# A change to a kernel

A Trainium2 kernel in raw Bass. Each change is traced through the code before it is run; then its result is given, and at the end why.

## The inputs

From the reference program:

~~~python
kernel_name = 'mk_xattn_ffn_d1_seqx_r8_51f745'
~~~

The reference program's inputs, by name, type and shape:

~~~text
x: float32 [8, 128, 512]
ctx_4096: float32 [8, 128, 512]
L0_xattn_Wq: float32 [512, 4096]
L0_xattn_bq: float32 [4096]
L0_xattn_Wkv: float32 [512, 2048]
L0_xattn_bkv: float32 [2048]
L0_xattn_Wo: float32 [4096, 512]
L0_xattn_bo: float32 [512]
L0_ffn_W_base: float32 [512, 512]
L0_ffn_b_base: float32 [512]
L0_ffn_lora_A: float32 [16, 8, 512]
L0_ffn_lora_B: float32 [16, 512, 8]
L0_ffn_router_W: float32 [16, 512]
L0_ffn_router_b: float32 [16]
L0_ffn_domain_prior: float32 [16]
L0_ffn_active: int32 [4]
~~~

## The kernel

This version passes the check below. Parts that the changes do not touch are left out, as marked.

~~~python
from contextlib import ExitStack
import concourse.bass as bass
from concourse import mybir
F32 = mybir.dt.float32
F32R = mybir.dt.float32r
I32 = mybir.dt.int32
ALU = mybir.AluOpType
ACT = mybir.ActivationFunctionType
AX_X = mybir.AxisListType.X
P = 128
B = 8
HID = 512
C = HID // P
G = 8
H = 4
UNITS = G * B
HALF = B // 2 * P
E_TOT, E_ACT, RANK = 16, 4, 8
ER, JR = E_TOT * RANK, E_ACT * RANK
STACK = 3 * JR
# ... lines 21 to 30 left out
JOB_BANK = [n % 4 for n in range(EARLY_JOBS)] + [2, 3, 2, 3]
# ... lines 32 to 36 left out
FIRST_ORDER = [("a", 1), ("b", 1), ("a", 2), ("b", 2), ("a", 6), ("b", 6), ("a", 7), ("b", 7),
# ... lines 38 to 43 left out
NQ = len(FIRST_ORDER)
# ... lines 45 to 51 left out
BLK = P // 4
# ... lines 53 to 56 left out
X_GROUP, Y_GROUP = 8, 6
# ... lines 58 to 69 left out
def build(nc, x, ctx_t, wq, wk, wv, wo, bq, bk, bv, bo, w_base, b_base, lora_a, lora_b,
          router_w, router_b, prior, active, out):
    stack = ExitStack()
    with stack:
        def sb(name, shape, dt=F32, within=stack):
            return within.enter_context(nc.sbuf_tensor(name, shape, dt))
        def ps(name, shape):
            return stack.enter_context(nc.psum_tensor(name, shape, F32))
        def sem(name):
            return stack.enter_context(nc.semaphore(name))
# ... lines 80 to 84 left out
        ident = sb("ident", [P, P])
        bias_q = sb("bias_q", [P, G * H])
        bias_k = sb("bias_k", [P, G])
        bias_v = sb("bias_v", [P, G])
# ... lines 89 to 97 left out
        act_i = sb("act_i", [P, E_ACT], I32)
        act_f = sb("act_f", [P, E_ACT])
        act_neg = sb("act_neg", [P, E_ACT])
        iota_i = sb("iota_i", [P, RANK], I32)
# ... lines 102 to 108 stand in the diff
        log_prior = sb("log_prior", [P, E_ACT])
        gate_bias = sb("gate_bias", [P, E_ACT])
        az = sb("az", [P, C, JR + E_ACT])
        gates = sb("gates", [P, 4, E_ACT])
        g_max, g_sum, g_inv = (sb(n, [P, 1]) for n in ("g_max", "g_sum", "g_inv"))
        za = sb("za", [P, 3, E_ACT, RANK])
        za_stack = sb("za_stack", [STACK + 2, P], F32R)
# ... lines 116 to 118 left out
        raw_q = sb("raw_q", [P, H, C, P])
        sum_q = sb("sum_q", [P, 2, 4, 2, P])
        with ExitStack() as first:
            ctx_hi = sb("ctx_hi", [P, C, B * P], F32R, first)
            ctx_lo = sb("ctx_lo", [P, C, B * P], F32R, first)
            wk_hi = sb("wk_hi", [P, 2, C, P], F32R, first)
            wk_lo = sb("wk_lo", [P, 2, C, P], F32R, first)
            raw_k = sb("raw_k", [P, 2, C, P], within=first)
            kst = sb("kst", [P, 2, HALF], within=first)
            x_32 = sb("x_32", [P, C, 4, C, BLK], within=first)
            xt_raw = sb("xt_raw", [P, C, 4, C, BLK], within=first)
            xt_sum = sb("xt_sum", [P, 4, 2, P], within=first)
            raw_v = sb("raw_v", [P, C, HID], within=first)
            wv_hi = sb("wv_hi", [P, C, HID], F32R, first)
            wv_lo = sb("wv_lo", [P, C, HID], F32R, first)
            vst = sb("vst", [P, 3, HID], within=first)
            kst_third = sb("kst_third", [P, HALF], within=first)
# ... lines 136 to 154 left out
        v_hi_even = sb("v_hi_even", [P, B, P], F32R)
        v_lo_even = sb("v_lo_even", [P, B, P], F32R)
        q_two_even = sb("q_two_even", [P, H, HALF])
        q_two, k_t = [q_two_even, q_two_odd], [k_even, k_odd]
        v_hi, v_lo = [v_hi_even, v_hi_odd], [v_lo_even, v_lo_odd]
        wb_raw = sum_q[:, :, :, :, :].rearrange("p i k c n -> p (i k c n)").rearrange("p (c n) -> p c n", c=C)
        wide = HALF_W + JR + E_ACT
        wa_hi, wa_lo = [xn[:, 0:3, :, :].rearrange("p k c n -> p (k c n)")[:, 0:C * 2 * wide].rearrange(
            "p (c k n) -> p c k n", c=C, k=2) for xn in (xn_hi, xn_lo)]
        x2_hi = [xn_hi[:, 3 + i, 0, :].rearrange("p (c n) -> p c n", c=C) for i in range(2)]
        x2_lo = [xn_lo[:, 3 + i, 0, :].rearrange("p (c n) -> p c n", c=C) for i in range(2)]
# ... lines 166 to 178 stand in the diff
        norm_x = raw_q[:, H - 1, :, :].rearrange("p c n -> p (c n)")
        x_kept = nc.dram_tensor("x_kept", (2, P, C, 4 * P), F32, kind="Internal").ap()
        pt_kept = nc.dram_tensor("pt_kept", (2, P, H, P), F32, kind="Internal").ap()
        score_ps = ps("score_ps", [P, 2, H * P])
        att_ps = ps("att_ps", [P, H * P])
        out_ps = ps("out_ps", [P, HID])
        qx_ps = ps("qx_ps", [P, 2, HALF])
# ... lines 186 to 192 stand in the diff
        rawk_in = [sem(f"rawk_in{i}") for i in range(2)]
        rawq_in = [sem(f"rawq_in{h}") for h in range(H)]
        rawo_in = [sem(f"rawo_in{h}") for h in range(H)]
# ... lines 196 to 212 left out
        prior_picked, prior_logged, gate_bias_done = (sem(n) for n in (
            "prior_picked", "prior_logged", "gate_bias_done"))
        bo_added = sem("bo_added")
        sum_step, wq_hi_done, wq_lo_done = sem("sum_step"), sem("wq_hi_done"), sem("wq_lo_done")
        q_done, qx_stored, qy_stored = sem("q_done"), sem("qx_stored"), sem("qy_stored")
# ... lines 218 to 222 left out
        attended, othi_stored, otlo_stored = sem("attended"), sem("othi_stored"), sem("otlo_stored")
        projected, y_added = sem("projected"), sem("y_added")
        wo_hi_done, wo_lo_done = sem("wo_hi_done"), sem("wo_lo_done")
        az_done, az_stored, bsel_done, bsel_hi, bsel_stored = (sem(n) for n in (
            "az_done", "az_stored", "bsel_done", "bsel_hi", "bsel_stored"))
# ... lines 228 to 234 stand in the diff
        block = stack.enter_context(nc.Block())
        def job_freed(bank, before=len(JOBS)):
            kind, m = JOBS[max(n for n in range(before) if JOB_BANK[n] == bank)]
# ... lines 238 to 242 left out
        def k_spills(i, jobs=2 * G):
            return 16 * [k_buffer(m) for m in range(jobs)].count(i)
# ... lines 245 to 251 left out
        def pt_early(t):
            return t != 1 and t <= LAST + 1
        def output_parts(u):
# ... lines 255 to 257 left out
            if u in (LAST - 3, LAST - 1):
                return [(G - 1, h) for h in ((0, 1) if u == LAST - 3 else (2, 3))]
            if w == B - 1 and 0 <= g < G - 2:
                return [(g + 1, 0), (g + 1, 1)]
            if w == 0 and 1 <= g < G - 1:
# ... lines 263 to 291 left out
        LAST = UNITS - B
        BASE_PARTS = {LAST - 2: (0, 1), LAST - 1: (2, 3)}
        @block.sync
        def _(sp):
# ... lines 296 to 317 left out
            def load_q(g, h):
                if g:
                    sp.wait_ge(wq_lo_done, NQ * (g - 1) + 1 + ORDER[g - 1].index(("a" if h < 2 else "b", 4)))
                    sp.wait_ge(sum_step, 8 * (g - 1) + (4 if h < 2 else 8))
                sp.dma_start(raw_q[:, h, :, :], wq[H * g + h, :, :, :]).then_inc(rawq_in[h], 16)
# ... lines 323 to 332 left out
            def load_values(g):
                for i in range(3):
                    sp.wait_ge(v_spilled[i], v_spills(i, B * (g // H + 1)))
                if g >= 2:
                    sp.wait_ge(attended, B * (g - 1))
                sp.dma_start(v_lo[g % 2][:, :, :].bitcast(F32), v_kept[g, :, :, :]).then_inc(v_in[g % 2], 16)
            def swap_x(i):
                sp.wait_ge(x_turned, 4 * i + 4)
                for a in range(H):
                    rows = slice(a * BLK, (a + 1) * BLK)
                    sp.dma_start(x_kept[i, :, a, :].rearrange("(c j) x -> j c x", c=H),
                                 x_32[rows, :, :, :, :].rearrange("j c r k i -> j c (r k i)")).then_inc(x_out, 16)
# ... lines 345 to 350 left out
            def swap_blocks(t):
                kept = pt_kept[t % 2, :, :, :]
                sp.wait_ge(turned, t + 1)
                for a in range(H):
                    rows = slice(a * BLK, (a + 1) * BLK)
                    sp.dma_start(kept[:, a, :].rearrange("(c j) x -> j c x", c=H),
                                 turned_32[rows, :, :, :].rearrange("j c h i -> j c (h i)")).then_inc(pt_out, 16)
# ... lines 358 to 368 left out
            sp.dma_start(act_i[:, :], active.to_broadcast([P, E_ACT])).then_inc(small_in, 16)
            sp.dma_start(prior_in[:, 0:1], prior).then_inc(small_in, 16)
            sp.dma_start(prior_in[:, 1:2], router_b).then_inc(small_in, 16)
            sp.dma_start(bias_q[:, :], bq).then_inc(small_in, 16)
            sp.dma_start(bias_k[:, :], bk).then_inc(small_in, 16)
            sp.dma_start(bias_v[:, :], bv).then_inc(small_in, 16)
# ... lines 375 to 410 left out
            for u in range(FIRST_SLOT, UNITS):
# ... lines 412 to 415 left out
                if w == 0 and 1 <= g < G - 1:
                    load_values(g + 1)
                if w == 1 and 0 <= g < G - 1:
                    load_o(g + 1, 0)
                    load_o(g + 1, 1)
                if w == 2 and g + 2 < G:
                    load_q(g + 2, 0)
                    load_q(g + 2, 1)
                if w == 3 and g + 2 < G:
                    load_q(g + 2, 2)
                    load_q(g + 2, 3)
                if w == 4 and 0 <= g < G - 1:
                    load_o(g + 1, 2)
                    load_o(g + 1, 3)
                if w == 5 and 0 <= g < G - 2:
                    load_k(g + 2)
                if u == 0:
# ... lines 433 to 435 left out
                    sp.dma_start(bo_all[:, :], bo.to_broadcast([P, HID])).then_inc(bo_in, 16)
                if u == 1:
                    load_values(1)
                if u == LAST - 4:
                    sp.wait_ge(wq_lo_done, NQ * G)
                    sp.dma_start(base_all[BIAS_ROWS, :], b_base.to_broadcast([2, HID])).then_inc(base_in, 16)
                    sp.dma_start(wb_raw, w_base.rearrange("c p n -> p c n")).then_inc(wb_in, 16)
                if unit(u + 3):
# ... lines 444 to 453 stand in the diff
            sp.wait_ge(out_stored, 16 * B)
        @block.gpsimd
        def _(pool):
            nc.gpsimd.memset(ident[:, :], 0.0).then_inc(const_done, 1)
# ... lines 458 to 460 left out
            nc.gpsimd.iota(iota_i[:, :], pattern=[[1, RANK]], base=0, channel_multiplier=-1).then_inc(const_done, 1)
            pool.wait_ge(const_done, 5)
            nc.gpsimd.affine_select(out=ident[:, :], in_=ident[:, :], compare_op=ALU.not_equal, fill=1.0,
                                    base=0, pattern=[[-1, P]], channel_multiplier=1).then_inc(ident_done, 1)
            def minus(dst, a, b):
                return nc.gpsimd.tensor_tensor(dst, a, b, ALU.subtract)
            def ctx_low(b):
                pool.wait_ge(ctx_hi_done, b + 1)
                cols = slice(b * P, (b + 1) * P)
                minus(ctx_lo[:, :, cols], ctx_raw[:, b, :, :], ctx_hi[:, :, cols].bitcast(F32)).then_inc(ctx_lo_late, 1)
            def low_k(g):
                pool.wait_ge(wk_hi_done, g + 1)
                minus(wk_lo[:, g % 2, :, :], raw_k[:, g % 2, :, :], wk_hi[:, g % 2, :, :].bitcast(F32)).then_inc(wk_lo_done, 1)
            def low_v(c):
                pool.wait_ge(wv_hi_done, C + c + 1)
                minus(wv_lo[:, c, :], raw_v[:, c, :], wv_hi[:, c, :].bitcast(F32)).then_inc(wv_lo_second, 1)
            def add_bo(b):
                if b == 0:
                    pool.wait_ge(bo_in, 16)
                pool.wait_ge(y_added, b + 1)
                nc.gpsimd.tensor_tensor(y[:, b, :], y[:, b, :], bo_all[:, :], ALU.add).then_inc(bo_added, 1)
            def power(first, count, seen):
                var = mean_rstd[:, first:first + count, 1]
                pool.wait_ge(eps_added, seen)
                nc.gpsimd.tensor_tensor(var, var, minus_half[:, 0:count], ALU.pow).then_inc(rstd_done, 1)
            def x_low(i):
                cols = slice(i * P, (i + 1) * P)
                pool.wait_ge(xhi_stored, 3 * i + 1)
                for k in range(2):
                    ins = minus(blocks_of(xn_lo[:, k, :, cols]), xt[2 * i][:, 2 * k:2 * k + 2, :, :],
                                blocks_of(xn_hi[:, k, :, cols].bitcast(F32)))
                ins.then_inc(xlo_stored, 1)
                pool.wait_ge(xhi_stored, 3 * i + 2)
                minus(blocks_of(xn_lo[:, 6, :, cols]), xt[2 * i + 1][:, 2:4, :, :],
                      blocks_of(xn_hi[:, 6, :, cols].bitcast(F32))).then_inc(xlo_stored, 1)
                pool.wait_ge(xhi_stored, 3 * i + 3)
                minus(xn_lo[:, 2:6, :, cols], xt_sum[:, :, :, :], xn_hi[:, 2:6, :, cols].bitcast(F32)).then_inc(xlo_stored, 1)
            def sums(g, pair):
# ... lines 499 to 501 left out
                at = 8 * g + 4 * i
                for h in range(2):
                    pool.wait_ge(rawq_in[2 * i + h], 16 * (g + 1))
                if g:
                    pool.wait_ge(wq_lo_done, NQ * (g - 1) + ORDER[g - 1].index((pair, 3)) + 1)
                nc.gpsimd.tensor_tensor(s[0], two[:, 0:2, :], two[:, 2:4, :], ALU.add).then_inc(sum_step, 1)
                minus(s[2], one[:, 0:2, :], two[:, 0:2, :]).then_inc(sum_step, 1)
                pool.wait_ge(sum_step, at + 1)
                minus(s[1], s[0], one[:, 0:2, :]).then_inc(sum_step, 1)
                pool.wait_ge(sum_step, at + 3)
                minus(s[3], one[:, 2:4, :], s[1]).then_inc(sum_step, 1)
            def low_q(n):
# ... lines 514 to 521 left out
                minus(wq_lo[:, n % RING, :, :], src, wq_hi[:, n % RING, :, :].bitcast(F32)).then_inc(wq_lo_done, 1)
            def low_o(g, h):
                pool.wait_ge(wo_hi_done, H * g + h + 1)
                hi, lo = output_homes(g, h)
                minus(lo, raw_o[:, h, :], hi.bitcast(F32)).then_inc(wo_lo_done, 1)
# ... lines 527 to 550 left out
            def x2_low(b):
                pool.wait_ge(x2hi_stored, b + 1)
                minus(x2_lo[b % 2], x2_t, x2_hi[b % 2].bitcast(F32)).then_inc(x2lo_stored, 1)
            def base_low_part(c):
# ... lines 555 to 563 stand in the diff
                      ).then_inc(az_lo_done, 1)
            def values_low(g):
                pool.wait_ge(v_hi_done, g + 1)
                minus(v_lo[g % 2][:, :, :], v_lo[g % 2][:, :, :].bitcast(F32), v_hi[g % 2][:, :, :].bitcast(F32)
                      ).then_inc(v_lo_done, 1)
            def pt_low(t):
                pool.wait_ge(pthi_stored, t + 1)
                minus(heads(pt_lo[:, :]), by_head(pt_raw[:, t % 2, :, :, :]), heads(pt_hi[:, :]).bitcast(F32)
                      ).then_inc(ptlo_stored, 1)
            for u in ALL_SLOTS:
# ... lines 574 to 579 left out
                for g_, i in slot_products(u):
                    n = NQ * g_ + i + RING
                    if n < NQ * G:
# ... lines 583 to 592 stand in the diff
                elif row:
                    x2_low(row)
                if LAST + 1 < u < UNITS:
                    power(u - LAST - 1, 1, 4 + u - LAST)
                if unit(u + 2) and u >= LAST:
                    pt_low(u + 2)
                if u == LAST:
# ... lines 600 to 606 left out
        def _(act):
            def copy(dst, src):
                return nc.scalar.activation(dst, src, ACT.Copy)
            def split_ctx(b):
                act.wait_ge(ctx_in[b], 16)
                copy(ctx_hi[:, :, b * P:(b + 1) * P], ctx_raw[:, b, :, :]).then_inc(ctx_hi_done, 1)
            def high_v(s, c):
# ... lines 614 to 616 left out
                copy(wv_hi[:, c, :], raw_v[:, c, :]).then_inc(wv_hi_done, 1)
            def high_k(g):
# ... lines 619 to 621 left out
                copy(wk_hi[:, g % 2, :, :], raw_k[:, g % 2, :, :]).then_inc(wk_hi_done, 1)
            def store_v(m):
# ... lines 624 to 626 left out
                copy(vst[:, m % 3, :], job_ps[JOB_BANK[JOB_AT[("v", m)]]]).then_inc(v_stored, 1)
# ... lines 628 to 634 left out
            def values_high(g):
                act.wait_ge(v_in[g % 2], 16 * (g // 2 + 1))
                if g >= 2:
                    act.wait_ge(attended, B * (g - 1))
                copy(v_hi[g % 2][:, :, :], v_lo[g % 2][:, :, :].bitcast(F32)).then_inc(v_hi_done, 1)
            def split_x(i):
                cols = slice(i * P, (i + 1) * P)
                act.wait_ge(xt_in, 16 * (i // 2 + 1))
                for k in range(2):
                    ins = copy(blocks_of(xn_hi[:, k, :, cols]), xt[2 * i][:, 2 * k:2 * k + 2, :, :])
                ins.then_inc(xhi_stored, 1)
                copy(blocks_of(xn_hi[:, 6, :, cols]), xt[2 * i + 1][:, 2:4, :, :]).then_inc(xhi_stored, 1)
            def split_sums(i):
                act.wait_ge(xt_summed, 4 * i + 4)
                copy(xn_hi[:, 2:6, :, i * P:(i + 1) * P], xt_sum[:, :, :, :]).then_inc(xhi_stored, 1)
            def high_q(n):
# ... lines 651 to 661 left out
                copy(wq_hi[:, n % RING, :, :], src).then_inc(wq_hi_done, 1)
            def high_o(g, h):
                act.wait_ge(rawo_in[h], 16 * (g + 1))
                if g == 0:
                    act.wait_ge(k_done, 2 * G)
                elif g < G - 1:
                    act.wait_ge(projected, H * (B * g - 1) + h + 1)
                else:
                    act.wait_ge(q_done, NQ * g + ORDER[g].index(("b", last_o_read[h])) + 1)
                copy(output_homes(g, h)[0], raw_o[:, h, :]).then_inc(wo_hi_done, 1)
            def store_qx(g, i):
# ... lines 673 to 681 left out
                act.wait_ge(q_done, NQ * g + i + 1)
# ... lines 683 to 694 left out
            def store_pt(t):
                act.wait_ge(pt_in[t % 2], 16 * (t // 2 + 1))
                if t:
                    act.wait_ge(attended, t)
                copy(heads(pt_hi[:, :]), by_head(pt_raw[:, t % 2, :, :, :])).then_inc(pthi_stored, 1)
            def store_ot(t):
                act.wait_ge(attended, t + 1)
# ... lines 702 to 724 left out
            act.wait_ge(small_in, 6 * 16)
# ... lines 726 to 745 left out
            def turn_x2(b):
# ... lines 747 to 753 left out
                src = qx_ps[:, 0, :].rearrange("p (c n) -> p c n", c=C)
                copy(x2_t, src).then_inc(x2t_stored, 1)
                copy(x2_hi[b % 2], src).then_inc(x2hi_stored, 1)
# ... lines 757 to 760 left out
            def base_high_part(c):
                act.wait_ge(wb_in, 16)
                act.wait_ge(q_done, NQ * (G - 1) + ORDER[G - 1].index(("b", 5 if c == C - 1 else 2)) + 1)
                copy(wa_hi[:, c, :, 0:HALF_W], wb_raw[:, c, :].rearrange("p (k n) -> p k n", k=2)
                     ).then_inc(wb_hi_done, 1)
            def store_zat(b):
                act.wait_ge(za_turned, b + 1)
                copy(za_stack[0:STACK, :], za_ps(b)).then_inc(za_hi, 1)
            for u in ALL_SLOTS:
                row, done = ffn_batches(u)
                g, w = divmod(u, B)
                if unit(u + 1) and pt_early(u + 1):
                    store_pt(u + 1)
                if done is not None:
# ... lines 775 to 788 stand in the diff
                        high_o(o_group, h)
# ... lines 790 to 798 stand in the diff
                    for o_group, h in parts[2:]:
                        high_o(o_group, h)
                elif w:
# ... lines 802 to 810 left out
                if u == LAST + 1:
# ... lines 812 to 814 left out
                for g_, i in slot_products(u):
                    if NQ * g_ + i + RING < NQ * G:
                        high_q(NQ * g_ + i + RING)
                for c in BASE_PARTS.get(u, ()):
                    base_high_part(c)
                if u == LAST - 3:
                    act.wait_ge(base_in, 16)
                    act.wait_ge(q_done, NQ * (G - 1) + ORDER[G - 1].index(("b", 4)) + 1)
                    copy(b_stack[BIAS_ROWS, :], base_all[BIAS_ROWS, :]).then_inc(bsel_hi, 1)
                    copy(za_stack[BIAS_ROWS, :], ones[BIAS_ROWS, :]).then_inc(bsel_hi, 1)
# ... lines 825 to 836 left out
        def _(dve):
            def selectors():
                dve.wait_ge(small_in, 6 * 16)
                nc.vector.tensor_scalar(bias_q[:, :], bias_q[:, :], SCALE, None, ALU.mult).then_inc(bias_done, 1)
                nc.vector.tensor_copy(act_f[:, :], act_i[:, :]).then_inc(sel_step, 1)
                dve.wait_ge(const_done, 5)
                nc.vector.tensor_copy(iota_f[:, :], iota_i[:, :]).then_inc(bias_done, 1)
                for i in range(2):
                    nc.vector.tensor_scalar(prior_rows[:, i, :], ones[0:E_TOT, :], prior_in[:, i:i + 1], None,
                                            ALU.mult).then_inc(sel_step, 1)
                dve.wait_ge(sel_step, 3)
                nc.vector.tensor_scalar(act_neg[:, :], act_f[:, :], 0.0, float(E_TOT), ALU.is_lt,
                                        ALU.mult).then_inc(sel_step, 1)
# ... lines 850 to 858 left out
                nc.vector.scalar_tensor_tensor(
                    sel_diff[:, :, :], act_f[:, :].unsqueeze(2).to_broadcast([P, E_ACT, RANK]), float(RANK),
                    iota_f[:, :].unsqueeze(1).to_broadcast([P, E_ACT, RANK]), ALU.mult, ALU.add).then_inc(sel_step, 1)
                nc.vector.tensor_scalar(low_row[:, 0:1], iota_f[:, 0:1], -(STACK + 1.0), None, ALU.is_equal).then_inc(
                    bias_done, 1)
                dve.wait_ge(bias_done, 3)
                nc.vector.tensor_scalar(low_row[:, 1:2], low_row[:, 0:1], -2.0, 1.0, ALU.mult, ALU.add).then_inc(
                    bias_done, 1)
                dve.wait_ge(sel_step, 8)
                nc.vector.tensor_scalar(
                    sel_r[:, :, :], sel_diff[:, :, :].rearrange("p e r -> p (e r)").unsqueeze(1).to_broadcast(
                        [P, 3, JR]), 0.0, None, ALU.is_equal).then_inc(sel_step, 1)
            def minus(dst, a, b):
                return nc.vector.tensor_tensor(dst, a, b, ALU.subtract)
            def ctx_low(b):
                dve.wait_ge(ctx_hi_done, b + 1)
                cols = slice(b * P, (b + 1) * P)
                minus(ctx_lo[:, :, cols], ctx_raw[:, b, :, :], ctx_hi[:, :, cols].bitcast(F32)).then_inc(ctx_lo_early, 1)
            def low_v(c):
                dve.wait_ge(wv_hi_done, c + 1)
                minus(wv_lo[:, c, :], raw_v[:, c, :], wv_hi[:, c, :].bitcast(F32)).then_inc(wv_lo_first, 1)
            def row_stats(j, b):
                nc.vector.bn_stats(stats[:, j, :], y[:, b, :]).then_inc(stats_done, 1)
            def row_aggr(first, count, seen):
                for i in range(count):
                    dve.wait_ge(stats_done, seen + i + 1)
                    nc.vector.bn_aggr(mean_rstd[:, first + i, :], stats[:, first + i, :]).then_inc(aggr_done, 1)
                var = mean_rstd[:, first:first + count, 1]
                dve.wait_ge(aggr_done, seen + count)
                nc.vector.tensor_scalar(var, var, EPS, None, ALU.add).then_inc(eps_added, 1)
            def row_norm(dst, j, b, powers):
                dve.wait_ge(rstd_done, powers)
                nc.vector.tensor_scalar(dst, y[:, b, :], mean_rstd[:, j, 0:1], mean_rstd[:, j, 1:2],
                                        ALU.subtract, ALU.mult).then_inc(rows_normed, 1)
# ... lines 893 to 910 left out
            def x_sums(i):
# ... lines 912 to 916 left out
                minus(t[0], two[:, 0:2, :, :], one[:, 0:2, :, :]).then_inc(xt_summed, 1)
                minus(t[2], two[:, 2:4, :, :], two[:, 0:2, :, :]).then_inc(xt_summed, 1)
                dve.wait_ge(xt_summed, 4 * i + 1)
                minus(t[1], two[:, 2:4, :, :], t[0]).then_inc(xt_summed, 1)
                dve.wait_ge(xt_summed, 4 * i + 3)
                minus(t[3], one[:, 2:4, :, :], t[1]).then_inc(xt_summed, 1)
# ... lines 923 to 930 left out
            def normalise(u):
# ... lines 932 to 935 left out
                nc.vector.tensor_tensor(prob[:, :, :], prob[:, :, :],
                                        inv_sum[:, par, :].unsqueeze(2).to_broadcast([P, H, P]),
                                        ALU.mult).then_inc(normed, 1)
# ... lines 939 to 955 left out
            def store_qy(g, i):
# ... lines 957 to 962 left out
                dve.wait_ge(q_done, NQ * g + i + 1)
# ... lines 964 to 966 left out
                nc.vector.scalar_tensor_tensor(dst, qy_ps[:, k, :], SCALE, other, ALU.mult,
                                               ALU.add).then_inc(qy_stored, 1)
# ... lines 969 to 979 left out
            pair_stats(3)
            for n in range(B, EARLY_JOBS):
                for j in NORMS.get(n, ()):
# ... lines 983 to 988 stand in the diff
            def gate_logits(b):
                if rides(b):
                    dve.wait_ge(rode, b + 1)
                else:
                    dve.wait_ge(lora_in_done, b - RIDING + 1)
                nc.vector.tensor_tensor(gates[:, 0, :], low_rank_ps(b)[:, JR:JR + E_ACT], gate_bias[:, :],
# ... lines 995 to 997 left out
            def gate_inputs(b):
# ... lines 999 to 1001 left out
                nc.vector.tensor_scalar(gates[:, 2, :], gates[:, 1, :], g_inv[:, 0:1], LORA_SCALING, ALU.mult,
                                        ALU.mult).then_inc(gate_step, 1)
                dve.wait_ge(gate_step, 5 * b + 4)
                z = low_rank_ps(b)[:, 0:JR].unsqueeze(1).to_broadcast([P, 3, JR]).rearrange(
                    "p s (e r) -> p s e r", e=E_ACT)
                alpha = gates[:, 2, :].unsqueeze(1).unsqueeze(3).to_broadcast([P, 3, E_ACT, RANK])
                nc.vector.tensor_tensor(za[:, :, :, :], z, alpha, ALU.mult).then_inc(gate_step, 1)
            def za_low(b):
                rows = slice(2 * JR, 3 * JR)
                dve.wait_ge(za_hi, b + 1)
                minus(za_stack[rows, :], za_ps(b)[rows, :], za_stack[rows, :].bitcast(F32)).then_inc(zat_stored, 1)
            def bias_rows():
                bias = b_stack[BIAS_ROWS, :]
                dve.wait_ge(bsel_hi, 1)
                nc.vector.tensor_scalar(bias_low[BIAS_ROWS, :], base_all[BIAS_ROWS, :], low_row[BIAS_ROWS, 0:1], None,
                                        ALU.mult).then_inc(bsel_stored, 1)
# ... lines 1018 to 1029 stand in the diff
                    row = y[:, b, :].rearrange("p (k n) -> p k n", k=2)
                else:
                    row = y[:, b, :]
                nc.vector.tensor_tensor(row, base_bank(b), row, ALU.add).then_inc(out_added, 1)
            for u in ALL_SLOTS:
# ... lines 1035 to 1042 left out
                if u == LAST + 1:
# ... lines 1044 to 1047 left out
                if LAST + 1 < u < UNITS:
                    row_stats(u - LAST - 1, u - LAST - 1)
                    row_aggr(u - LAST - 1, 1, B + u - LAST - 1)
                if unit(u + 3):
                    normalise(u + 3)
                if LAST + 1 < u < UNITS:
                    second_norm(u - LAST - 1)
# ... lines 1055 to 1060 left out
                if unit(u) and projects_first(u) and u != LAST - 1:
                    add_y(u)
                if unit(u + 1):
                    ot_low(u + 1)
                if u == LAST - 1:
# ... lines 1066 to 1072 stand in the diff
                    add_y(u)
                if LAST <= u < UNITS:
                    dve.wait_ge(y_added, u + 1)
                if u == LAST:
# ... lines 1077 to 1092 left out
        def _(pe):
            def three(dst, terms, start=True, stop=True, onto=False):
                n = len(terms)
                for i, (s_hi, s_lo, m_hi, m_lo) in enumerate(terms):
                    nc.tensor.matmul(dst, s_hi, m_hi, start=start and i == 0, stop=False, skip_group_check=onto)
                    nc.tensor.matmul(dst, s_hi, m_lo, start=False, stop=False, skip_group_check=onto)
                    ins = nc.tensor.matmul(dst, s_lo, m_hi, start=False, stop=stop and i == n - 1, skip_group_check=onto)
                return ins
            def job(n):
# ... lines 1102 to 1104 left out
                if kind == "k":
                    g, half = divmod(m, 2)
                    cols = slice(half * HALF, (half + 1) * HALF)
                    pe.wait_ge(wk_lo_done, g + 1)
                    three(job_ps[JOB_BANK[n]], [(wk_hi[:, g % 2, c, :], wk_lo[:, g % 2, c, :], ctx_hi[:, c, cols],
                                           ctx_lo[:, c, cols]) for c in range(C)]).then_inc(k_done, 1)
                else:
                    s, b = divmod(m, B)
                    cols = slice(b * P, (b + 1) * P)
                    if s == 0:
                        pe.wait_ge(*((ctx_lo_early, b + 1) if b < 4 else (ctx_lo_late, b - 3)))
                    for c in range(C):
                        if b == 0:
                            pe.wait_ge(wv_lo_second if s else wv_lo_first, c + 1)
                        ins = three(job_ps[JOB_BANK[n]], [(ctx_hi[:, c, cols], ctx_lo[:, c, cols], wv_hi[:, c, :],
                                                           wv_lo[:, c, :])], start=c == 0, stop=c == C - 1)
                    ins.then_inc(v_done, 1)
            def turn_rows(src, dst):
                for c in range(C):
                    ins = nc.tensor.transpose(dst[:, c * P:(c + 1) * P], src[:, c * P:(c + 1) * P], ident[:, :])
                ins.then_inc(rows_turned, 1)
            def product(g, i):
                pair, prod = ORDER[g][i]
                k, n = PAIR[pair], NQ * g + i
                pe.wait_ge(wq_lo_done, n + 1)
# ... lines 1130 to 1133 left out
                if prod == 2 and g:
                    pe.wait_ge(qy_stored, y_count(g - 1, pair, 3))
                if prod in (5, 3):
                    pe.wait_ge(qy_stored, y_count(g, pair, {5: 2, 3: 5}[prod]))
# ... lines 1138 to 1141 left out
            def scores(v):
                g, b = divmod(v, B)
                if b == 0:
                    pe.wait_ge(k_in[g % 2], 16 * (g // 2 + 1))
                    pe.wait_ge(qx_stored, x_count(g, "b", 4))
                    pe.wait_ge(qy_stored, y_count(g, "b", 2))
                if b == 4:
                    pe.wait_ge(qy_stored, y_count(g, "b", 3))
                pe.wait_ge(exped, v - 1) if v >= 2 else pe.wait_ge(*job_freed(v))
                cols = slice((b % 4) * P, (b % 4 + 1) * P)
                for h in range(H):
                    q = q_one[:, h, cols] if b < 4 else q_two[g % 2][:, h, cols]
                    ins = nc.tensor.matmul(score_ps[:, v % 2, h * P:(h + 1) * P], q, k_t[g % 2][:, b * P:(b + 1) * P],
                                           start=True, stop=True)
                ins.then_inc(scored, 1)
            def attend(t):
# ... lines 1158 to 1162 left out
                three(att_ps[:, :], [(v_hi[g % 2][:, b, :], v_lo[g % 2][:, b, :], pt_hi[:, :], pt_lo[:, :])]
                      ).then_inc(attended, 1)
            def project(u, of=range(H)):
# ... lines 1166 to 1171 left out
                for h in of:
                    if b == 0:
                        pe.wait_ge(wo_lo_done, H * g + h + 1)
                    cols = slice(h * P, (h + 1) * P)
                    hi, lo = output_homes(g, h)
                    for i, (s, m) in enumerate(((ot_hi, hi), (ot_hi, lo), (ot_lo, hi))):
                        ins = nc.tensor.matmul(project_bank(u)[:, :], s[:, par, cols], m,
                                               start=(h == 0 and i == 0), stop=(h == H - 1 and i == 2))
                    ins.then_inc(projected, 1)
            pe.wait_ge(ident_done, 1)
            for _ in range(WARM_UP):
                nc.tensor.matmul(qx_ps[:, 0, 0:P], ident[:, :], ident[:, :], start=True, stop=True)
            for n in range(EARLY_JOBS):
                job(n)
                if n == 21:
                    pe.wait_ge(sel_step, 9)
                    for i in range(2):
# ... lines 1189 to 1194 stand in the diff
                pe.wait_ge(rows_normed, B + b + 1)
                if b:
                    pe.wait_ge(x2hi_stored, b)
# ... lines 1198 to 1222 stand in the diff
                    pe.wait_ge(gate_step, 5 * b)
                pe.wait_ge(az_stored, 1)
                for c in range(C):
                    ins = nc.tensor.matmul(low_rank_ps(b), x2_t[:, c, :], az[:, c, :],
                                           start=(c == 0), stop=(c == C - 1))
                ins.then_inc(lora_in_done, 1)
            def turn_za(b):
# ... lines 1230 to 1232 left out
                nc.tensor.matmul(za_ps(b), za[:, :, :, :].rearrange("p s e r -> p (s e r)"), ident[:, :],
                                 start=True, stop=True).then_inc(za_turned, 1)
            def base_riding(b):
                pe.wait_ge(wb_lo_done, C)
                pe.wait_ge(az_lo_done, 1)
# ... lines 1238 to 1244 stand in the diff
                    for c in range(C):
                        for m in (wa_hi, wa_lo):
                            nc.tensor.matmul(dst, x2_hi[b % 2][:, c, :], m[:, c, k, 0:width],
                                             start=(c == 0 and m is wa_hi), stop=False)
                    pe.wait_ge(x2lo_stored, b + 1)
                    for c in range(C):
                        ins = nc.tensor.matmul(dst, x2_lo[b % 2][:, c, :], wa_hi[:, c, k, 0:width],
                                               start=False, stop=c == C - 1)
                    if k == 0:
                        ins.then_inc(rode, 1)
# ... lines 1255 to 1267 left out
                    nc.tensor.matmul(base_bank(b), x2_lo[b % 2][:, c, :], wa_hi[:, c, :, 0:HALF_W],
                                     start=False, stop=False)
            def lora_out(b):
# ... lines 1271 to 1276 stand in the diff
                                               b_stack[:, k * HALF_W:(k + 1) * HALF_W], start=False, stop=True,
                                               skip_group_check=True)
                    ins.then_inc(ffn_done, 1)
                else:
                    nc.tensor.matmul(base_bank(b), za_stack[:, :], b_stack, start=False,
                                     stop=True).then_inc(ffn_done, 1)
            for u in ALL_SLOTS:
                row, done = ffn_batches(u)
# ... lines 1285 to 1294 stand in the diff
                    base_riding(0)
                elif row is not None:
                    turn_x2(row)
# ... lines 1298 to 1303 left out
                if u == LAST + 1:
# ... lines 1305 to 1374 left out
~~~

## The check

Each version is built for the chip and then run in the instruction-level simulator with its race detector on. The run must end, and the outputs must be finite and agree with the reference within bounds. A version can fail by a data race, a semaphore race, a deadlock, NaN or inf, wrong values, a read of memory that it has not written, or a refusal by the build. The simulator fills memory that was never written with NaN and refuses most reads of bytes that still belong to an earlier tile.

## Change 1, to the kernel above

~~~diff
--- before.py
+++ after.py
@@ -102,7 +102,8 @@
         iota_f = sb("iota_f", [P, RANK])
         sel_diff = sb("sel_diff", [P, E_ACT, RANK])
         sel_r = sb("sel_r", [P, 3, JR])
-        sel_parts = sb("sel_parts", [P, 2, 3, JR], F32R)
+        row_f = sb("row_f", [STACK, 2])
+        row_i = sb("row_i", [STACK, 2], I32)
         sel_e = sb("sel_e", [E_TOT, E_ACT])
         prior_in = sb("prior_in", [E_TOT, 2])
         prior_rows = sb("prior_rows", [E_TOT, 2, P])
@@ -166,13 +167,11 @@
         last_o = [(3, 1), (4, 1), (5, 0), (2, 1)]
         last_o_read = [6, 7, 4, 5]
         b_stack = xn_hi[0:STACK + 2, 5, 1, :]
-        la_raw = raw_q[:, 0, :, :].rearrange("p c n -> p (c n)")
-        rw_raw = raw_q[0:E_TOT, 1, :, :].rearrange("p c n -> p (c n)")
-        lb_raw = raw_q[:, 2, :, :].rearrange("p c n -> p (c n)")
+        a_rows = raw_q[0:JR + E_ACT, 0, :, :].rearrange("p c n -> p (c n)")
+        lb_rows = raw_q[0:STACK, 2, :, :].rearrange("p c n -> p (c n)")
         base_all = raw_q[:, 3, :, :].rearrange("p c n -> p (c n)")
         x2_t = q_first[:, 0, :].rearrange("p (c n) -> p c n", c=C)
         bias_low = q_first[:, 1, :]
-        lb_hi, lb_lo = [v[:, 0:H, :].rearrange("p b n -> p (b n)") for v in (v_hi_even, v_lo_even)]
         norm_y = q_one[:, 0:2, :]
         k_kept = nc.dram_tensor("k_kept", (G, P, B * P), F32, kind="Internal").ap()
         v_kept = nc.dram_tensor("v_kept", (G, P, B, P), F32, kind="Internal").ap()
@@ -186,7 +185,7 @@
         qy_ps = ps("qy_ps", [P, 2, HALF])
         k_buffers = [kst[:, 0, :], kst[:, 1, :], kst_third[:, :]]
         job_ps = [score_ps[:, 0, :], score_ps[:, 1, :], att_ps[:, :], out_ps[:, :]]
-        small_in, ffn_in, bo_in, base_in, wb_in = (sem(n) for n in ("small_in", "ffn_in", "bo_in", "base_in", "wb_in"))
+        small_in, bo_in, base_in, wb_in = (sem(n) for n in ("small_in", "bo_in", "base_in", "wb_in"))
         ctx_in = [sem(f"ctx_in{b}") for b in range(B)]
         x_in = [sem(f"x_in{j}") for j in range(B)]
         rawv_in = [sem(f"rawv_in{c}") for c in range(C)]
@@ -228,7 +227,8 @@
         x2t_stored, x2hi_stored, x2lo_stored = sem("x2t_stored"), sem("x2hi_stored"), sem("x2lo_stored")
         wb_hi_done, wb_lo_done = sem("wb_hi_done"), sem("wb_lo_done")
         lora_in_done, gate_step, gate_exped = sem("lora_in_done"), sem("gate_step"), sem("gate_exped")
-        sel_split, lb_hi_done, lb_lo_done = sem("sel_split"), sem("lb_hi_done"), sem("lb_lo_done")
+        rows_picked, rows_known, a_in, lb_in = sem("rows_picked"), sem("rows_known"), sem("a_in"), sem("lb_in")
+        b_low_done = sem("b_low_done")
         az_hi_done, az_lo_done, rode = sem("az_hi_done"), sem("az_lo_done"), sem("rode")
         za_turned, za_hi, zat_stored = sem("za_turned"), sem("za_hi"), sem("zat_stored")
         ffn_done, out_added = sem("ffn_done"), sem("out_added")
@@ -444,10 +444,6 @@
                     swap_blocks(u + 3)
                 for n in LATE_JOBS.get(u, ()):
                     spill_k(JOBS[n][1])
-                if u == LAST - 4:
-                    sp.dma_start(la_raw, lora_a).then_inc(ffn_in, 16)
-                    sp.dma_start(rw_raw, router_w).then_inc(ffn_in, 16)
-                    sp.dma_start(lb_raw, lora_b).then_inc(ffn_in, 16)
             for b in range(B):
                 sp.wait_ge(out_added, b + 1)
                 sp.dma_start(out[b, :, :], y[:, b, :]).then_inc(out_stored, 16)
@@ -555,9 +551,22 @@
                 pool.wait_ge(wb_hi_done, c + 1)
                 minus(wa_lo[:, c, :, 0:HALF_W], wb_raw[:, c, :].rearrange("p (k n) -> p k n", k=2),
                       wa_hi[:, c, :, 0:HALF_W].bitcast(F32)).then_inc(wb_lo_done, 1)
-            def lb_low():
-                pool.wait_ge(lb_hi_done, 1)
-                minus(lb_lo, lb_raw, lb_hi.bitcast(F32)).then_inc(lb_lo_done, 1)
+            def gather():
+                pool.wait_ge(rows_known, 4)
+                pool.wait_ge(wq_lo_done, NQ * G)
+                nc.gpsimd.indirect_dma_start(
+                    a_rows[0:JR, :], None, lora_a, bass.IndirectOffsetOnAxis(ap=row_i[0:JR, 0:1], axis=0)
+                ).then_inc(a_in, 16)
+                nc.gpsimd.indirect_dma_start(
+                    a_rows[JR:JR + E_ACT, :], None, router_w, bass.IndirectOffsetOnAxis(ap=row_i[0:E_ACT, 1:2], axis=0)
+                ).then_inc(a_in, 16)
+                nc.gpsimd.indirect_dma_start(
+                    lb_rows, None, lora_b, bass.IndirectOffsetOnAxis(ap=row_i[0:STACK, 0:1], axis=0)
+                ).then_inc(lb_in, 16)
+            def b_low():
+                rows = slice(JR, 2 * JR)
+                pool.wait_ge(bsel_hi, 3)
+                minus(b_stack[rows, :], lb_rows[rows, :], b_stack[rows, :].bitcast(F32)).then_inc(b_low_done, 1)
             def az_low():
                 pool.wait_ge(az_hi_done, 1)
                 minus(wa_lo[:, :, 0, HALF_W:wide], az[:, :, :], wa_hi[:, :, 0, HALF_W:wide].bitcast(F32)
@@ -583,10 +592,12 @@
                         if n % NQ in (0, 2):
                             sums(n // NQ, "a" if n % NQ == 0 else "b")
                         low_q(n)
+                if u == LAST - 4:
+                    gather()
                 if u in BO_SLOTS:
                     add_bo(BO_SLOTS.index(u))
                 if u == LAST:
-                    lb_low()
+                    b_low()
                 if u == LAST + 1:
                     az_low()
                     x2_low(0)
@@ -775,14 +786,12 @@
                     store_zat(done)
                 if row:
                     turn_x2(row)
-                if u == LAST + 1:
-                    act.wait_ge(az_done, 2)
+                if u == LAST:
+                    act.wait_ge(az_done, 1)
                     az_ps = qx_ps[:, 1, 0:C * (JR + E_ACT)].rearrange("p (c n) -> p c n", c=C)
                     copy(az[:, :, :], az_ps).then_inc(az_stored, 1)
                     act.wait_ge(az_stored, 1)
                     copy(wa_hi[:, :, 0, HALF_W:wide], az[:, :, :]).then_inc(az_hi_done, 1)
-                    act.wait_ge(bsel_done, 1)
-                    copy(b_stack[0:STACK, :], qy_ps[0:STACK, 1, :]).then_inc(bsel_hi, 1)
                 parts = output_parts(u)
                 if w == 0 or u == -1:
                     for o_group, h in parts[:2]:
@@ -790,9 +799,8 @@
                 if unit(u + 3):
                     exps(u + 3)
                 if u == LAST:
-                    act.wait_ge(ffn_in, 3 * 16)
-                    act.wait_ge(attended, LAST)
-                    copy(lb_hi, lb_raw).then_inc(lb_hi_done, 1)
+                    act.wait_ge(lb_in, 16)
+                    copy(b_stack[0:STACK, :], lb_rows).then_inc(bsel_hi, 1)
                 if u == -1:
                     store_pt(1)
                     store_ot(0)
@@ -983,6 +991,13 @@
                     first_norm(j)
                 if n in SPLITS:
                     x_sums(SPLITS[n])
+            dve.wait_ge(rows_picked, 1)
+            for i, rows in enumerate((STACK, E_ACT)):
+                nc.vector.tensor_scalar(row_f[0:rows, i:i + 1], qy_ps[0:rows, 0, (2 + i) * RANK:(2 + i) * RANK + 1], -1.0,
+                                        None, ALU.mult).then_inc(rows_known, 1)
+            dve.wait_ge(rows_known, 2)
+            for i, rows in enumerate((STACK, E_ACT)):
+                nc.vector.tensor_copy(row_i[0:rows, i:i + 1], row_f[0:rows, i:i + 1]).then_inc(rows_known, 1)
             dve.wait_ge(prior_logged, 1)
             nc.vector.tensor_tensor(gate_bias[:, :], qy_ps[:, 0, E_ACT:2 * E_ACT], log_prior[:, :],
                                     ALU.add).then_inc(gate_bias_done, 1)
@@ -1018,12 +1033,6 @@
                 dve.wait_ge(bsel_stored, 1)
                 nc.vector.scalar_tensor_tensor(bias, bias.bitcast(F32), low_row[BIAS_ROWS, 1:2], bias_low[BIAS_ROWS, :],
                                                ALU.mult, ALU.add).then_inc(bsel_stored, 1)
-            def select_parts():
-                for part in range(2):
-                    for rows, taken in ((slice(0, 3, 2), 1.0 - part), (slice(1, 2), float(part))):
-                        nc.vector.tensor_scalar(sel_parts[:, part, rows, :],
-                                                sel_r[:, rows, :], taken, None,
-                                                ALU.mult).then_inc(sel_split, 1)
             def add_ffn(b):
                 dve.wait_ge(ffn_done, b + 1)
                 if rides(b):
@@ -1066,7 +1075,6 @@
                     add_y(u)
                 if u == LAST - 3:
                     bias_rows()
-                    select_parts()
                 if row is not None:
                     gate_inputs(row)
                 if unit(u) and not projects_first(u):
@@ -1189,6 +1197,10 @@
                         ins = nc.tensor.matmul(qy_ps[:, 0, i * E_ACT:(i + 1) * E_ACT], prior_rows[:, i, :],
                                                sel_e[:, :], start=True, stop=True)
                     ins.then_inc(prior_picked, 1)
+                    nc.tensor.matmul(qy_ps[0:STACK, 0, 2 * RANK:3 * RANK], sel_r[:, :, :].rearrange("p s n -> p (s n)"),
+                                     iota_f[:, :], start=True, stop=True)
+                    nc.tensor.matmul(qy_ps[0:E_ACT, 0, 3 * RANK:4 * RANK], sel_e[:, :], iota_f[0:E_TOT, :],
+                                     start=True, stop=True).then_inc(rows_picked, 1)
             pe.wait_ge(xlo_stored, 12)
             pe.wait_ge(gate_bias_done, 1)
             def turn_x2(b):
@@ -1198,25 +1210,14 @@
                 else:
                     pe.wait_ge(qx_stored, X_GROUP * G)
                 turn_rows(norm_y[:, b % 2, :], qx_ps[:, 0, :])
-            def lora_weights(first):
-                pe.wait_ge(ffn_in, 3 * 16)
+            def lora_weights():
+                pe.wait_ge(a_in, 2 * 16)
                 pe.wait_ge(qx_stored, X_GROUP * G)
-                for c in (first, first + 1):
-                    at = c * (JR + E_ACT)
-                    cols = slice(c * P, (c + 1) * P)
-                    nc.tensor.matmul(qx_ps[:, 1, at:at + JR], la_raw[:, cols],
-                                     sel_r[:, 0, :], start=True, stop=True)
-                    ins = nc.tensor.matmul(qx_ps[:, 1, at + JR:at + JR + E_ACT], rw_raw[:, cols], sel_e[:, :],
-                                           start=True, stop=True)
+                count = JR + E_ACT
+                for c in range(C):
+                    ins = nc.tensor.transpose(qx_ps[:, 1, c * count:(c + 1) * count], a_rows[:, c * P:(c + 1) * P],
+                                              ident[0:count, 0:count])
                 ins.then_inc(az_done, 1)
-            def lora_select():
-                pe.wait_ge(qy_stored, Y_GROUP * G)
-                pe.wait_ge(sel_split, 4)
-                pe.wait_ge(lb_lo_done, 1)
-                for part, lb in enumerate((lb_hi, lb_lo)):
-                    ins = nc.tensor.matmul(qy_ps[0:STACK, 1, :], sel_parts[:, part, :, :].rearrange("p s n -> p (s n)"),
-                                           lb, start=part == 0, stop=part == 1)
-                ins.then_inc(bsel_done, 1)
             def lora_in(b):
                 pe.wait_ge(x2t_stored, b + 1)
                 if b > RIDING:
@@ -1238,7 +1239,7 @@
                 if b:
                     pe.wait_ge(out_added, b)
                 else:
-                    pe.wait_ge(bsel_hi, 3)
+                    pe.wait_ge(qy_stored, Y_GROUP * G)
                 pe.wait_ge(x2hi_stored, b + 1)
                 for k, width in enumerate((wide, HALF_W)):
                     dst = qy_ps[:, k, 0:width]
@@ -1271,6 +1272,7 @@
                 pe.wait_ge(zat_stored, b + 1)
                 pe.wait_ge(bsel_hi, 3)
                 pe.wait_ge(bsel_stored, 2)
+                pe.wait_ge(b_low_done, 1)
                 if rides(b):
                     for k in range(2):
                         ins = nc.tensor.matmul(qy_ps[:, k, 0:HALF_W], za_stack[:, :],
@@ -1285,10 +1287,7 @@
                 for v in scored_in(u):
                     scores(v)
                 if u == LAST - 1:
-                    lora_weights(0)
-                if u == LAST + 1:
-                    lora_weights(2)
-                    lora_select()
+                    lora_weights()
                 if done is not None:
                     turn_za(done)
                 if row == 0:
~~~

### Trace

1. The diff, in order.
- SBUF: `sel_parts` goes; `row_f` and `row_i` ([96,2]) arrive.
- Views: `a_rows` = `raw_q[0:36,0]` and `lb_rows` = `raw_q[0:96,2]` replace `la_raw`, `rw_raw`, `lb_raw`; `lb_hi`/`lb_lo` go.
- Semaphores: `ffn_in`, `sel_split`, `lb_hi_done`, `lb_lo_done` go; `rows_picked`, `rows_known`, `a_in`, `lb_in`, `b_low_done` come.
- SP: three loads go.
- Pool: `gather()` at LAST-4; `b_low()` replaces `lb_low()` at LAST.
- ACT: the `az` copies move from LAST+1 to LAST with `az_done` 1; `b_stack` is filled from `lb_rows`.
- DVE: row numbers after the early jobs; `select_parts` goes.
- PE: two matmuls into `qy_ps[:,0,16:32]`; `lora_weights` becomes four transposes; `lora_select` goes; `base_riding(0)` waits on `qy_stored`; `lora_out` gains `b_low_done`.

2. Row numbers. `iota` has pattern step 1 and channel multiplier -1, so `iota_f[p,r] = r - p`. `sel_r[p,s,(e,r)]` is 1 where `8*act[e] + r - p = 0`. The product's column 0 on row m is therefore -p_m. `tensor_scalar` by -1.0 gives p_m, at most 127, exact in fp32 and int32. The column read is `(2+0)*8 = 16`, the first of `2*RANK:3*RANK`. For experts, `(2+1)*8 = 24` gives -e over `iota_f[0:16,:]`, provided `sel_e` is one-hot as its use on `prior_rows` demands. Shapes [96,8] and [4,8] are legal.

3. Are those operands ready on PE? It has `pe.wait_ge(sel_step, 9)`. The ninth step is `sel_r`, issued after DVE waited on `bias_done` 3, which covers `iota_f`. The prior matmuls already read `sel_e` behind the same wait. On DVE, `rows_known` reaches 2, is waited, then the int copies bring it to 4, and Pool waits for 4. Closed.

4. Is the `qy_ps` bank shared badly? HALF is 4*128 = 512 columns, so `qy_ps[:,0]` is one bank. Columns 0:8 hold the prior values and 16:32 the new products. `start=True` clears bits, not data, and each new group is a single matmul, so the prior values survive. Later `product` writes wait on `gate_bias_done`, issued after DVE's wait for `rows_known` 2, so the row reads are finished.

5. A timing question in that bank: `prior_picked` fires before the two new matmuls. Whoever makes `log_prior` presumably reads columns 0:4 after `prior_picked`, while PE may still write 16:32. The Trainium skill's PSUM page says two engines on one bank and quadrant collide even at different columns, reads against reads included. That reader and its waits lie in left-out lines. Bytes are disjoint, but bank separation is not proven. This remains open.

6. Gather. `pool.wait_ge(wq_lo_done, NQ * G)` waits on Pool's own increments. Could the last `low_q` be issued after slot LAST-4 = 52? Then Pool would hang. `gather()` stands after the `slot_products` loop of slot 52, and products run RING ahead. `slot_products` and RING are left out. What is printed: ACT at LAST-3 waits on `base_in`, whose load follows SP's wait for all `NQ*G` lows, and ACT's `high_q` loop precedes that. So every high is issued by slot 53. Slot 52 is not settled by printed lines, and no failure is shown.

7. Gather shapes and homes. `row_i[0:32,0:1]` covers s=0 in (e,r) order; 0:96 repeats it three times; `row_i[0:4,1:2]` gives experts. Sources of 128, 16 and 128 rows bound the indices. Repeated source rows are harmless in a gather. Destination rows differ: `a_rows` 0:32 and 32:36, each 512 wide. Earlier readers of `raw_q` are covered by `wq_lo_done`, the wait the removed SP loads followed. Two DMAs share `a_in`, but the only wait is the full 32. `lb_in` has one DMA and waits for 16. Indirect DMA belongs to GpSimd. Closed.

8. `lora_weights` at slot 55 waits `a_in` 32 and `qx_stored`. For c=0 it writes columns 0:36; c=1 36:72; c=3 108:144, in `qx_ps` bank 1. Each transposed [36,128] block gives [128,36] with A rows then router rows, matching `az[:, c, 0:36]`. The identity is `ident[0:36,0:36]`. `az_done` reaches 1, and ACT waits 1 in slot 56, after PE's slot 55. `turn_x2` uses bank 0.

9. ACT writes `wa_hi[:, :, 0, 256:292]` one slot earlier. With wide = 292, c=3 begins at 1752, so its slice is 2008:2044, inside plane 1 (1024:2048). ACT's `base_high_part` waits in slots 54 and 55 already demanded the b,2 product for that region and b,5 for the part reaching plane 2. The earlier write closes on ACT's own queue.

10. `b_stack` is `xn_hi` plane (5,1). ACT wrote its bias rows at LAST-3 after waiting for b,4; the same wait protects rows 0:96 now. `last_o` has (5,0), not (5,1). ACT copies high values to rows 0:96, then Pool at `bsel_hi` 3 rewrites rows 32:64 as raw minus high. The stack is high, low, high, against `za_stack` high, high, low. The third `bsel_hi` is this copy, since slot 53 gave two on the same engine. ACT's `lb_in` wait carries to Pool.

11. Does `b_low` stall Pool in a cycle? It waits for ACT after `exps(59)` in slot 56. The old `lb_low` waited for `lb_hi_done` issued at that same point, additionally behind `attended`. The new chain is no longer.

12. `base_riding(0)` overwrites both `qy_ps` banks. The old wait covered ACT's read of bank 1, which is gone. `qy_stored` 48 covers the DVE reads. `lora_out` waits `bsel_hi` 3, `bsel_stored` 2 and `b_low_done` 1 before reading `b_stack`. Space shrinks by 768 bytes and grows by 16; semaphores grow by one.

13. Weighing: no printed line shows a certain fault. Remaining doubts are the shared bank after `prior_picked` and the last `low_q` slot, both in left-out lines. The riskiest new access is Pool's in-place rewrite of `b_stack[32:64]`, closed by `pool.wait_ge(bsel_hi, 3)` before it and `pe.wait_ge(b_low_done, 1)` after it. The forecast is a pass.

Verdict before the run: it passes the check (chance of passing: 73 in 100).

### Result

The version failed with a data race.

~~~text
PsumBankConflict: PSUM bank conflict (core 0): Activation READ(qy_ps) and the earlier DVE READ(qy_ps) both use PSUM bank 6, partitions 0-31, and nothing orders them: the earlier instruction is DVE instruction #75 and engine Activation is only synchronized with DVE instructions through #73.
Prior Instruction I-3255 : DVE TensorScalarPtr out=[dt.float32@row_f_set+1:[[2, 4], [1, 1]]] in=[dt.float32@qy_ps_set+24:[[1024, 4], [1, 1]], -1] op0=AluOpType.mult reverse0=False op1=AluOpType.bypass reverse1=False apply_transpose=False is_tensor_scalar_addr=False is_scalar_tensor_tensor=False is_tensor_tensor_scan=False negate_second_output=False  update:S[rows_known]++1
Current Instruction I-1692 : ACT Activation wait:S[prior_picked]>=1 out=[dt.float32@log_prior_set:[[4, 128], [1, 4]]] in=[dt.float32@qy_ps_set:[[1024, 128], [1, 4]], dt.float32@prior_eps_set:[[1, 128], [1, 1]], 1, 0] func=ActivationFunctionType.Ln  update:S[prior_logged]++1
~~~

## Trying a fix

Step 5 left this open: the `qy_ps` bank holding both `log_prior`'s input and the row numbers. Bank 6 is read by Activation's `Ln` after `prior_picked`, and by DVE #75, the expert row read at column 24, after `rows_picked` only. DVE must wait for `prior_logged` first, and `prior_picked` is moved behind PE's last write there.

~~~diff
--- before.py
+++ after.py
@@ -228,5 +228,5 @@
         wb_hi_done, wb_lo_done = sem("wb_hi_done"), sem("wb_lo_done")
         lora_in_done, gate_step, gate_exped = sem("lora_in_done"), sem("gate_step"), sem("gate_exped")
-        rows_picked, rows_known, a_in, lb_in = sem("rows_picked"), sem("rows_known"), sem("a_in"), sem("lb_in")
+        rows_known, a_in, lb_in = sem("rows_known"), sem("a_in"), sem("lb_in")
         b_low_done = sem("b_low_done")
         az_hi_done, az_lo_done, rode = sem("az_hi_done"), sem("az_lo_done"), sem("rode")
@@ -992,5 +992,5 @@
                 if n in SPLITS:
                     x_sums(SPLITS[n])
-            dve.wait_ge(rows_picked, 1)
+            dve.wait_ge(prior_logged, 1)
             for i, rows in enumerate((STACK, E_ACT)):
                 nc.vector.tensor_scalar(row_f[0:rows, i:i + 1], qy_ps[0:rows, 0, (2 + i) * RANK:(2 + i) * RANK + 1], -1.0,
@@ -999,5 +999,4 @@
             for i, rows in enumerate((STACK, E_ACT)):
                 nc.vector.tensor_copy(row_i[0:rows, i:i + 1], row_f[0:rows, i:i + 1]).then_inc(rows_known, 1)
-            dve.wait_ge(prior_logged, 1)
             nc.vector.tensor_tensor(gate_bias[:, :], qy_ps[:, 0, E_ACT:2 * E_ACT], log_prior[:, :],
                                     ALU.add).then_inc(gate_bias_done, 1)
@@ -1197,9 +1196,8 @@
                         ins = nc.tensor.matmul(qy_ps[:, 0, i * E_ACT:(i + 1) * E_ACT], prior_rows[:, i, :],
                                                sel_e[:, :], start=True, stop=True)
-                    ins.then_inc(prior_picked, 1)
                     nc.tensor.matmul(qy_ps[0:STACK, 0, 2 * RANK:3 * RANK], sel_r[:, :, :].rearrange("p s n -> p (s n)"),
                                      iota_f[:, :], start=True, stop=True)
                     nc.tensor.matmul(qy_ps[0:E_ACT, 0, 3 * RANK:4 * RANK], sel_e[:, :], iota_f[0:E_TOT, :],
-                                     start=True, stop=True).then_inc(rows_picked, 1)
+                                     start=True, stop=True).then_inc(prior_picked, 1)
             pe.wait_ge(xlo_stored, 12)
             pe.wait_ge(gate_bias_done, 1)
~~~

PE now finishes all four small products before `prior_picked`, Activation reads the bank next, and DVE reads it only after `prior_logged`. DVE already had that wait a few lines later, so no new cycle is expected. `rows_picked` has no further use, which brings the semaphore count back by one. The main risk is a later fault that the early race hid, chiefly Pool's wait for its own last `low_q` in `gather`. Chance of passing: 77 in 100.

The patched version failed with a data race.

~~~text
RaceCondition: Serialization hazard (Pool instruction with Q7 core 2 reading SBUF partitions 32-47 then Pool instruction with Q7 core 0 reading SBUF partitions 32-47): the earlier instruction is Pool instruction #278 and engine Pool is only synchronized with Pool instructions through #267 when the current instruction issues; two Q7 cores both reading, or both writing, the same 16 SBUF partitions at the same time can corrupt data and hang the Pool engine (seen on trn2 hardware). Make the Pool engine wait for the earlier instruction's completion before it issues the current one.
Earlier instruction:
I-1496 :  PL TensorTensor wait:S[wb_hi_done]>=4 out=[dt.float32r@xn_lo_set+1752:[[7168, 128], [292, 2], [1, 256]]] in=[dt.float32@sum_q_set+1536:[[2048, 128], [1, 512]], dt.float32@xn_hi_set+1752:[[7168, 128], [292, 2], [1, 256]]] op=AluOpType.subtract  update:S[wb_lo_done]++1
Current instruction:
[cut]
~~~

### A second try, on top of the first

The first fault is gone: no bank conflict is reported, and another fault that it hid now shows. Pool #278 is `base_low_part(3)`, all 128 partitions, where core 2 serves 32-47. The current instruction's text is cut, but core 0 on 32-47 needs a start partition of 32, and among the printed Pool compute instructions only `b_low`, with `rows = slice(JR, 2 * JR)`, starts there. Its wait on `bsel_hi` orders it after ACT's copies, not after #278; change 1 put this instruction on Pool. Pool work on either side needs ordering against it. A wait for `wb_lo_done` would cure only the earlier side, leaving later full-height work such as `pt_low`. DVE has no Q7 cores, and `za_low` already subtracts there on offset rows, so `b_low` belongs on DVE.

~~~diff
--- before.py
+++ after.py
@@ -564,8 +564,4 @@
                     lb_rows, None, lora_b, bass.IndirectOffsetOnAxis(ap=row_i[0:STACK, 0:1], axis=0)
                 ).then_inc(lb_in, 16)
-            def b_low():
-                rows = slice(JR, 2 * JR)
-                pool.wait_ge(bsel_hi, 3)
-                minus(b_stack[rows, :], lb_rows[rows, :], b_stack[rows, :].bitcast(F32)).then_inc(b_low_done, 1)
             def az_low():
                 pool.wait_ge(az_hi_done, 1)
@@ -597,6 +593,4 @@
                 if u in BO_SLOTS:
                     add_bo(BO_SLOTS.index(u))
-                if u == LAST:
-                    b_low()
                 if u == LAST + 1:
                     az_low()
@@ -1033,4 +1027,8 @@
                 nc.vector.scalar_tensor_tensor(bias, bias.bitcast(F32), low_row[BIAS_ROWS, 1:2], bias_low[BIAS_ROWS, :],
                                                ALU.mult, ALU.add).then_inc(bsel_stored, 1)
+            def b_low():
+                rows = slice(JR, 2 * JR)
+                dve.wait_ge(bsel_hi, 3)
+                minus(b_stack[rows, :], lb_rows[rows, :], b_stack[rows, :].bitcast(F32)).then_inc(b_low_done, 1)
             def add_ffn(b):
                 dve.wait_ge(ffn_done, b + 1)
@@ -1059,4 +1057,6 @@
                 if unit(u + 3):
                     normalise(u + 3)
+                if u == LAST:
+                    b_low()
                 if LAST + 1 < u < UNITS:
                     second_norm(u - LAST - 1)
~~~

No printed Pool compute instruction then starts off partition 0, so the core mapping agrees throughout. DVE waits for ACT's copy just after `normalise(59)`; that copy follows `exps(59)` and needs only `lb_in` besides, so no cycle appears. Both inputs start in partition 32's quadrant. `lora_out` still waits for `b_low_done`. What remains is some ordering that Pool drew from its `bsel_hi` wait, or a fault in left-out lines. No memory or semaphore is added. Chance of passing: 81 in 100.

The patched version passed the check.

The last run, in the simulator and not on a chip, confirms the added wait and the move to DVE together. The patch cures both faults and keeps the change: DVE's row reads now follow `prior_logged`, `prior_picked` follows all four small products, and the b subtraction is no longer on Pool. "So the core mapping agrees throughout" rests on Pool lines that are left out; the run reports no further core conflict. "DVE must wait for `prior_logged`" is too strong: the row products could instead use `qy_ps[..., 1, ...]`. "needs only `lb_in` besides" omits that ACT's copy also stands behind `act.wait_ge(az_done, 1)` in that slot.

## Why change 1 failed

Two rules decide the case. The Trainium skill's PSUM page has two engines on one bank and quadrant collide, read against read at different columns included. Before the change `dve.wait_ge(prior_logged, 1)` stood ahead of DVE's `gate_bias` read. On a chip harm comes where the accesses coincide: `PSUM_COLLISION`, status 1004, mostly wrong data for colliding reads. For this kernel: not run.

In a Pool compute instruction the Q7 cores are counted from the operand's start partition, so a start of 32 shifts every core by two. Before the change `lb_low` covered all 128 partitions, so each core kept its own. The message's current instruction is cut, so that it was `b_low` is inferred from core 0 on partitions 32-47; the fault goes away when `b_low` leaves Pool.

The trace in hindsight. Step 5 reached the right bank and rule, then left the matter "open", and step 13 forecast a pass. It looked only at PE's writes against the unseen reader. The printed code settled more: `gate_bias` needs `log_prior` behind `dve.wait_ge(prior_logged, 1)`, and the new reads of `qy_ps[..., 0, ...]` stand before that wait. Its doubt about PE concerned another pair: Activation's `Ln` carries the wait for `prior_picked`, which fired before the two new matmuls. The messages do not name that pair.

Step 4 closed the sharing by accumulation bits and later `product` writes, without listing every engine pair on the bank.

Step 11 says that the new chain "is no longer", but ACT's `act.wait_ge(az_done, 1)` moved from slot LAST+1 into slot LAST ahead of the copy, so the chain gained that link; no deadlock came of it. Step 11 judged only a cycle, and step 13 called the in-place rewrite of `b_stack[32:64]` closed by its waits on ACT and by PE's wait. Neither asked what orders it against Pool's own neighbouring work, though `slice(JR, 2 * JR)` starts at 32 and the replaced `lb_low` started at 0. Step 6's doubt about `wq_lo_done` does not hold: the patched version keeps that wait and runs to the end. The counts 16, 24, 36 and 2008:2044 recount correctly.

To carry over. When a change adds products and reads to a PSUM bank that already serves another engine, list every pair of accesses by different engines on that bank and quadrant, reads included, and require each pair to be ordered, directly or through other waits. Disjoint columns do not order them, and neither does a semaphore that fires before the earlier access is complete. When it gives Pool an instruction with another start partition, check its order against Pool's own neighbours too.
